# A change to a kernel

A Trainium2 kernel in Tile for eight cores. Each change is traced through the code before it is run; then its result is given, and at the end why.

## The inputs

From the reference program:

~~~python
kernel_name = 'mk_seq_postln_d1_jaxref_r8_13f5da'
~~~

The reference program's inputs, by name, type and shape, before any split over the cores:

~~~text
L0_attn_hidden_states: bfloat16 [2, 512, 512]
L0_attn_w_in: bfloat16 [1284, 512]
L0_attn_conv_w: bfloat16 [768, 4]
L0_attn_conv_b: bfloat16 [768]
L0_attn_A_log: bfloat16 [4]
L0_attn_D: bfloat16 [4]
L0_attn_dt_bias: bfloat16 [4]
L0_attn_w_out: bfloat16 [512, 512]
L0_attn_ln1_w: bfloat16 [512]
L0_attn_ln2_w: bfloat16 [512]
L0_attn_gate_w: bfloat16 [1792, 512]
L0_attn_up_w: bfloat16 [1792, 512]
L0_attn_down_w: bfloat16 [512, 1792]
L0_ffn_w_gate: bfloat16 [8, 170, 64]
L0_ffn_w_up: bfloat16 [8, 170, 64]
L0_ffn_w_down: bfloat16 [8, 64, 170]
~~~

## The kernel

This version passes the check below.

~~~python
from contextlib import ExitStack
import numpy as np
import concourse.bass as bass
import concourse.tile as tile
from concourse import mybir
from concourse.libnrt import ArmIdentity
from concourse.replica_groups import get_dma_mask_from_physical
F32 = mybir.dt.float32
BF16 = mybir.dt.bfloat16
ALU = mybir.AluOpType
ACT = mybir.ActivationFunctionType
EPS = 1e-5
_TRIPLES = [(1, 2, 3), (1, 4, 5), (1, 7, 6), (2, 4, 6), (2, 5, 7), (3, 4, 7), (3, 6, 5)]
def _oct_signs():
    s = np.zeros((8, 8, 8))
    s[0, 0, 0] = 1.0
    for i in range(1, 8):
        s[0, i, i] = 1.0
        s[i, 0, i] = 1.0
        s[i, i, 0] = -1.0
    for a, b, c in _TRIPLES:
        for x, y, z in ((a, b, c), (b, c, a), (c, a, b)):
            s[x, y, z] = 1.0
            s[y, x, z] = -1.0
    return [[int(s[i ^ k, i, k]) for k in range(8)] for i in range(8)]
SIGN = _oct_signs()
ARRIVALS = (1, 2, 4, 3, 5, 6, 7)
SG = ((1, 1), (1, -1), (-1, 1), (-1, -1))
def input_shard_spec():
    return {}
def kernel(tc, ins, outs):
    nc = tc.nc
    P = "L0_attn_"
    ins = {k: v[tuple(slice(None) for _ in v.shape)] for k, v in ins.items()}
    out_d = outs[0][:, :, :].flatten_outer_dims()
    x_d = ins[P + "hidden_states"].flatten_outer_dims()
    w_in = ins[P + "w_in"]
    HV = (slice(0, 256), slice(256, 512))
    with (
        nc.allow_low_precision(reason="bf16 operands, f32 accumulation"),
        nc.allow_non_contiguous_dma(reason="small parameter vectors"),
        tc.sbuf_pool(name="w", bufs=1) as wp,
        tc.sbuf_pool(name="act", bufs=1) as ap,
        tc.psum_pool(name="ps", bufs=8) as pp,
        ExitStack() as ctx,
    ):
        def ps(name, dt=F32):
            return pp.tile([128, 512 if dt == F32 else 1024], dt, name=name, tag="b")
        def mm(out, lhsT, rhs, start, stop, **kw):
            nc.tensor.matmul(out, lhsT=lhsT, rhs=rhs, start=start, stop=stop, **kw)
        def ts(out, in0, s1, op0=ALU.mult, s2=None, op1=None, eng=None):
            kw = {} if op1 is None else {"op1": op1}
            (eng or nc.vector).tensor_scalar(out=out, in0=in0, scalar1=s1, scalar2=s2, op0=op0, **kw)
        def tt(out, in0, in1, op, eng=None):
            (eng or nc.vector).tensor_tensor(out=out, in0=in0, in1=in1, op=op)
        def rsqrt(out, a, b):
            tt(out, a, b, ALU.add, eng=nc.gpsimd)
            tt(out, out, nhalf[:], ALU.pow, eng=nc.gpsimd)
        def stt(out, in0, scalar, in1, op0, op1, **kw):
            nc.vector.scalar_tensor_tensor(out=out, in0=in0, scalar=scalar, in1=in1, op0=op0, op1=op1, **kw)
        def act(out, in_, func, **kw):
            nc.scalar.activation(out=out, in_=in_, func=func, **kw)
        ctx.enter_context(tc.manual_schedule(engines={
            mybir.EngineType.PE, mybir.EngineType.Activation, mybir.EngineType.DVE, mybir.EngineType.Pool,
            mybir.EngineType.SP}))
        LNEXP = "natural_log_exp_and_others"
        nc.scalar.preload_act_table_set(LNEXP)
        wbx = wp.tile([128, 4, 256], BF16, name="wbx")
        xs = [ap.tile([128, 512], BF16, name=f"x{s}") for s in range(4)]
        for arm in tc.SwitchCoreId([mybir.EngineType.Activation, mybir.EngineType.Pool], n=128):
            for s, eng in ((3, nc.scalar), (1, nc.gpsimd), (2, nc.scalar), (0, nc.gpsimd)):
                chunk = (arm.logical + s + 5) % 8
                eng.dma_start(out=xs[s][:], in_=x_d[chunk * 128:chunk * 128 + 128, :])
        ones = wp.tile([128, 128], BF16, name="ones")
        nc.vector.memset(ones[:], 1.0)
        par = {n: wp.tile([128, w], BF16, name="par" + n) for n, w in (("c", 512), ("1", 128), ("d", 512), ("2", 128), ("h", 12))}
        for n in ("1", "d", "c", "2", "h"):
            nc.vector.memset(par[n][:], 0.0)
        heat = wp.tile([128, 512], BF16, name="heat")
        nc.vector.memset(heat[:], 0.0)
        def warm(n, cols=512):
            heatp = ps("heatp")
            for _ in range(n):
                mm(heatp[:, 0:cols], ones[:], heat[:, 0:cols], True, True)
        ident = wp.tile([128, 128], BF16, name="ident")
        nc.gpsimd.affine_select(out=ident[:], in_=ones[:], pattern=[[-1, 128]], compare_op=ALU.is_equal,
                                fill=0.0, base=0, channel_multiplier=1)
        cw = wp.tile([128, 6, 4], BF16, name="cw")
        cb = wp.tile([128, 768], BF16, name="cb")
        half1 = wp.tile([128, 128], BF16, name="half1")
        hp = wp.tile([128, 3, 4], F32, name="hp")
        nc.vector.memset(half1[:], 0.5)
        nc.vector.memset(cb[:], 0.0)
        later = wp.tile([128, 128], BF16, name="later")
        tri = wp.tile([128, 128], BF16, name="tri")
        nc.gpsimd.dma_start(out=par["d"][0:4, :], in_=w_in[1280:1284, :])
        nc.gpsimd.dma_start(out=par["h"][0:1, 0:4], in_=ins[P + "dt_bias"].unsqueeze(0))
        og = wp.tile([80, 17, 64], BF16, name="og")
        ou = wp.tile([80, 17, 64], BF16, name="ou")
        od = wp.tile([128, 4, 170], BF16, name="od")
        def load_up(t, n, part, eng):
            rr = (slice(0, 9), slice(9, 17))[part]
            eng.dma_start(out=t[:, rr, :], in_=ins[n].rearrange("j (g r) d -> (j g) r d", r=17)[:, rr, :])
        def load_down(lo, eng):
            eng.dma_start(out=od[:, lo:lo + 2, :],
                                in_=ins["L0_ffn_w_down"].rearrange("k (q r) d -> (k q) r d", r=4)[:, lo:lo + 2, :])
        load_up(og, "L0_ffn_w_gate", 0, nc.scalar)
        nc.gpsimd.dma_start(out=par["h"][0:1, 4:8], in_=ins[P + "A_log"].unsqueeze(0))
        nc.gpsimd.dma_start(out=par["h"][0:1, 8:12], in_=ins[P + "D"].unsqueeze(0))
        load_up(og, "L0_ffn_w_gate", 1, nc.gpsimd)
        nc.gpsimd.dma_start(out=cb[0:1, :], in_=ins[P + "conv_b"].unsqueeze(0))
        nc.gpsimd.dma_start(out=par["2"][0:4, :], in_=ins[P + "ln2_w"].rearrange("(k p) -> k p", p=128))
        nc.gpsimd.affine_select(out=later[:], in_=ones[:], pattern=[[-1, 128]], compare_op=ALU.is_gt,
                                fill=0.0, base=0, channel_multiplier=1)
        nc.gpsimd.affine_select(out=tri[:], in_=ones[:], pattern=[[1, 128]], compare_op=ALU.is_ge,
                                fill=0.0, base=0, channel_multiplier=-1)
        diag = wp.tile([128, 24, 128], BF16, name="diag")
        cwf = cw[:].rearrange("p g j -> p (g j)")
        def diags(lo, hi):
            nc.gpsimd.affine_select(
                out=diag[:, lo:hi, :], in_=cwf[:, lo:hi].unsqueeze(2).to_broadcast([128, hi - lo, 128]),
                pattern=[[0, hi - lo], [-1, 128]], compare_op=ALU.is_equal, fill=0.0, base=0, channel_multiplier=1)
        wdt = wp.tile([128, 4, 4], BF16, name="wdt")
        wc = wp.tile([128, 4, 512], BF16, name="wc")
        wz = wp.tile([128, 4, 512], BF16, name="wz")
        wo = wp.tile([128, 4, 512], BF16, name="wo")
        nc.sync.dma_start(out=par["1"][0:4, :], in_=ins[P + "ln1_w"].rearrange("(k p) -> k p", p=128))
        nc.sync.dma_start_transpose(out=wbx[:], in_=w_in[512:768, :])
        nc.sync.dma_start(out=par["c"][0:6, :], in_=ins[P + "conv_w"].rearrange("(g p) j -> g (p j)", p=128))
        nc.sync.dma_start_transpose(out=wc[:], in_=w_in[768:1280, :])
        nc.sync.dma_start_transpose(out=wz[:], in_=w_in[0:512, :])
        nc.sync.dma_start_transpose(out=wo[:], in_=ins[P + "w_out"][:, :])
        GR = [(0, 4), (4, 3), (7, 4), (11, 3)]
        wg = [wp.tile([128, 4, 896], BF16, name=f"wg{i}") for i in range(2)]
        wu = wp.tile([128, 4, 1792], BF16, name="wu")
        wdq = []
        WD = (7, 5, 2)
        wd = [wp.tile([128, n, 512], BF16, name=f"wd{i}") for i, n in enumerate(WD)]
        for i in range(2):
            nc.sync.dma_start_transpose(out=wg[i][:], in_=ins[P + "gate_w"][i * 896:(i + 1) * 896, :])
        nc.sync.dma_start_transpose(out=wu[:], in_=ins[P + "up_w"][:, :])
        for i, c0 in enumerate((0, 7 * 128, 12 * 128)):
            nc.sync.dma_start_transpose(out=wd[i][:], in_=ins[P + "down_w"][:, c0:c0 + WD[i] * 128])
        for t, n in zip(wd, WD):
            wdq += [t[:, m, :] for m in range(n)]
        pv = nc.vector.partition_id()
        steps = wp.tile([128, 7], F32, name="steps")
        nc.vector.memset(steps[:, 0:3], 0.0)
        nc.vector.memset(steps[:, 3:7], 1.0)
        mask = wp.tile([128, 4], F32, name="mask")
        nc.vector.tensor_copy(out=mask[:], in_=steps[:, bass.ds(pv % 4, 4)])
        eps1 = wp.tile([128, 1], F32, name="eps1")
        nc.vector.memset(eps1[:], EPS)
        every = ap.tile([128, 8, 512], BF16, name="every")
        sums = ap.tile([128, 5], F32, name="sums")
        nc.vector.memset(sums[:], 0.0)
        negm = wp.tile([128, 128], BF16, name="negm")
        nc.vector.memset(negm[:], -1.0 / 512)
        onesf = wp.tile([128, 128], F32, name="onesf")
        nc.vector.memset(onesf[:], 1.0)
        sgn = wp.tile([128, 2], F32, name="sgn")
        nc.vector.memset(sgn[0:64, 0:1], 1.0)
        nc.vector.memset(sgn[64:128, 0:1], -1.0)
        nc.vector.memset(sgn[0:64, 1:2], -1.0)
        nc.vector.memset(sgn[64:128, 1:2], 1.0)
        xpre = ap.tile([128, 515], BF16, name="xpre")
        bpre = ap.tile([128, 515], BF16, name="bpre")
        cpre = ap.tile([128, 4, 131], BF16, name="cpre")
        nc.vector.memset(xpre[:, 0:3], 0.0)
        nc.vector.memset(bpre[:, 0:3], 0.0)
        Am = ap.tile([128, 8, 128], BF16, name="Am")
        Ar = ap.tile([128, 4, 128], BF16, name="Ar")
        odp = wp.tile([128, 4, 256], BF16, name="odp")
        ss = ap.tile([128, 4], F32, name="ss")
        r1 = ap.tile([128, 4], F32, name="r1")
        junk = ap.tile([128, 512], F32, name="junk")
        junkv = ap.tile([128, 512], BF16, name="junkv")
        dg = wp.tile([128, 4, 128], BF16, name="dg")
        xtp = {s: ps("xt_ps", BF16) for s in (1, 2)}
        own = ps("own_ps")
        xtp[0] = ps("xt_ps", BF16)
        warm(3)
        mones = wp.tile([128, 3, 128], BF16, name="mones")
        for s in range(3):
            ts(mones[:, s, :], ones[:], mask[:, s:s + 1])
        ln1f = wp.tile([128, 4], F32, name="ln1f")
        xT = ap.tile([128, 4, 515], BF16, name="xT")
        OWN = slice(387, 515)
        r3 = ap.tile([128, 1], F32, name="r3")
        nc.vector.memset(r1[:, 3:4], 1.0)
        def square(s):
            act(junk[:], xs[s][:], ACT.Square, accum_out=ss[:, s:s + 1])
        def rscale(out, lo, hi):
            act(out, ss[:, lo:hi], ACT.Ln, scale=1.0 / 512, bias=eps1[:])
            act(out, out, ACT.Exp, scale=-0.5)
        def plain_t(s):
            for k in range(4):
                nc.tensor.transpose(xtp[s][:, k * 128:(k + 1) * 128], xs[s][:, k * 128:(k + 1) * 128], ident[:])
        def by_ln1(out, in_):
            tt(out, in_, ln1f[:].unsqueeze(2).to_broadcast([128, 4, out.shape[2]]), ALU.mult)
        def evac(s):
            by_ln1(xT[:, :, s * 128:s * 128 + 128], xtp[s][:, 0:512].rearrange("p (k t) -> p k t", t=128))
        def project(s):
            rows = slice(s * 128, (s + 1) * 128)
            for g, t in ((0, xp), (1, bp)):
                for k in range(4):
                    mm(t[:, rows], wbx[:, k, g * 128:(g + 1) * 128],
                       xT[:, k, OWN if s == 3 else rows], k == 0, k == 3)
        square(3)
        rscale(r3[:], 3, 4)
        square(2)
        wdp = ps("wdp")
        mm(wdp[:, 16:20], par["1"][:], ident[:, 0:4], True, True)
        nc.vector.tensor_copy(out=ln1f[:], in_=wdp[:, 16:20])
        plain_t(1)
        evac(1)
        ts(dg[:, 3, :], ident[:], r3[:])
        warm(1, 256)
        plain_t(2)
        evac(2)
        nc.vector.tensor_copy(out=xT[:, :, 384:387], in_=xT[:, :, 381:384])
        plain_t(0)
        evac(0)
        for k in range(4):
            mm(own[:, k * 128:(k + 1) * 128], xs[3][:, k * 128:(k + 1) * 128], dg[:, 3, :], True, True)
        dtp = ps("dtp")
        xp, bp = ps("xp"), ps("bp")
        project(1)
        by_ln1(xT[:, :, OWN], own[:].rearrange("p (k t) -> p k t", t=128))
        cr = par["c"][:].rearrange("g (p j) -> g j p", j=4)
        for j in range(4):
            mm(wdp[:, 24 + j * 6:30 + j * 6], cr[:, j, :], ident[:, 0:6], True, True)
        for k in range(4):
            mm(wdp[:, k * 4:k * 4 + 4], par["d"][:, k * 128:(k + 1) * 128], ident[:, 0:4], True, True)
        square(1)
        square(0)
        nc.scalar.copy(out=wdt[:].rearrange("p k h -> p (k h)"), in_=wdp[:, 0:16])
        act(cw[:].rearrange("p g j -> p j g"), wdp[:, 24:48].rearrange("p (j g) -> p j g", j=4), ACT.Copy, scale=0.5)
        project(2)
        rscale(r1[:, 0:3], 0, 3)
        def dt_proj(s):
            for k in range(4):
                mm(dtp[:, s * 4:s * 4 + 4], xT[:, k, OWN if s == 3 else slice(s * 128, s * 128 + 128)], wdt[:, k, :], k == 0, k == 3)
        project(0)
        for s in range(3):
            dt_proj(s)
        project(3)
        dt_proj(3)
        act(dg[:, 0, :], ident[:], ACT.Copy, scale=r1[:, 0:1])
        for s in (1, 2):
            ts(dg[:, s, :], ident[:], r1[:, s:s + 1])
        nc.vector.memset(odp[:], 0.0)
        mm(wdp[:, 48:60], ones[:], par["h"][:], True, True)
        nc.scalar.copy(out=hp[:].rearrange("p n h -> p (n h)"), in_=wdp[:, 48:60])
        negA = wp.tile([128, 4], F32, name="negA")
        act(negA[:], hp[:, 1, :], ACT.Exp)
        load_up(ou, "L0_ffn_w_up", 0, nc.gpsimd)
        diags(0, 8)
        load_up(ou, "L0_ffn_w_up", 1, nc.gpsimd)
        diags(8, 16)
        nc.scalar.copy(out=xpre[:, 387:515], in_=xp[:, 384:512])
        nc.scalar.copy(out=bpre[:, 387:515], in_=bp[:, 384:512])
        rbp = ps("rbp")
        rb = ap.tile([128, 384], BF16, name="rb")
        v = ap.tile([128, 4, 4], F32, name="v")
        nv = ap.tile([128, 4, 4], F32, name="nv")
        dt = ap.tile([128, 4, 4], F32, name="dt")
        dtm = ap.tile([128, 4, 4], F32, name="dtm")
        a = ap.tile([128, 4, 4], F32, name="a")
        nA = wp.tile([128, 4, 4], F32, name="nA")
        ab = ap.tile([128, 16], BF16, name="ab")
        alo = ap.tile([128, 16], BF16, name="alo")
        af = a[:].rearrange("p s h -> p (s h)")
        tt(v[:], dtp[:, 0:16].rearrange("p (s h) -> p s h", s=4), r1[:].unsqueeze(2).to_broadcast([128, 4, 4]), ALU.mult)
        tt(v[:], v[:], hp[:, 0, :].unsqueeze(1).to_broadcast([128, 4, 4]), ALU.add)
        stt(nv[:], v[:], -1.0, v[:], ALU.mult, ALU.min)
        stt(nA[:], mask[:].unsqueeze(2).to_broadcast([128, 4, 4]), -1.0, negA[:].unsqueeze(1).to_broadcast([128, 4, 4]),
            ALU.mult, ALU.mult)
        for s in range(3):
            mm(rbp[:, s * 128:(s + 1) * 128], mones[:, s, :], dg[:, s, :], True, True)
        nc.scalar.copy(out=rb[:], in_=rbp[:, 0:384])
        cps = [ps("c_ps") for hh in range(2)]
        for hh in range(2):
            for h in range(2):
                for k in range(4):
                    hd_ = hh * 2 + h
                    mm(cps[hh][:, h * 131:(h + 1) * 131], wc[:, k, hd_ * 128:(hd_ + 1) * 128], xT[:, k, 384:515], k == 0, k == 3)
        tt(xpre[:, 3:387], xp[:, 0:384], rb[:], ALU.mult)
        act(nv[:], nv[:], ACT.Exp)
        act(nv[:], nv[:], ACT.Ln, bias=1.0)
        nc.scalar.preload_act_table_set("exp_and_others")
        stt(dt[:], v[:], 0.0, nv[:], ALU.max, ALU.add)
        tt(a[:], dt[:], nA[:], ALU.mult)
        aU = [ap.tile([128, 4, 128], BF16, name=f"aU{i}") for i in range(2)]
        nc.vector.tensor_copy(out=ab[:], in_=af)
        tt(alo[:], af, ab[:], ALU.subtract)
        for i, t in enumerate((ab, alo)):
            nc.gpsimd.affine_select(
                out=aU[i][:], in_=t[:, 12:16].unsqueeze(2).to_broadcast([128, 4, 128]),
                pattern=[[0, 4], [1, 128]], compare_op=ALU.is_ge, fill=0.0, base=0, channel_multiplier=-1)
        diags(16, 24)
        load_down(0, nc.gpsimd)
        dI = wp.tile([128, 4, 128], BF16, name="dI")
        nc.gpsimd.affine_select(
            out=dI[:], in_=hp[:, 2, :].unsqueeze(2).to_broadcast([128, 4, 128]),
            pattern=[[0, 4], [-1, 128]], compare_op=ALU.is_equal, fill=0.0, base=0, channel_multiplier=1)
        tt(bpre[:, 3:387], bp[:, 0:384], rb[:], ALU.mult)
        tt(dtm[:], dt[:], mask[:].unsqueeze(2).to_broadcast([128, 4, 4]), ALU.mult)
        for hh, cp in ((0, nc.vector.tensor_copy), (1, nc.scalar.copy)):
            c3 = cps[hh][:, 0:262].rearrange("p (h q) -> p h q", h=2)
            cp(out=cpre[:, 2 * hh:2 * hh + 2, 3:131], in_=c3[:, :, 3:131])
            tt(cpre[:, 2 * hh:2 * hh + 2, 0:3], c3[:, :, 0:3], rb[:, 381:384].unsqueeze(1).to_broadcast([128, 2, 3]), ALU.mult)
        sc = ap.tile([128, 3], F32, name="sc")
        tht = ap.tile([128, 6], F32, name="tht")
        sud = ap.tile([128, 1], F32, name="sud")
        isud = ap.tile([128, 1], F32, name="isud")
        raw = {n: wp.tile([128, w], BF16, name="raw" + n) for n, w in (("1", 1360), ("m", 512), ("r", 512))}
        low = {n: wp.tile([128, w], BF16, name="low" + n) for n, w in (("1", 1360), ("m", 512), ("r", 512))}
        nhalf = wp.tile([128, 1], F32, name="nhalf")
        nc.vector.memset(nhalf[:], -0.5)
        W1 = {sg: wp.tile([128, 4, 340], BF16, name=f"W1{n}") for n, sg in enumerate(SG)}
        Wm = {sg: wp.tile([128, 8, 64], BF16, name=f"Wm{n}") for n, sg in enumerate((1, -1))}
        Wr = {sg: wp.tile([128, 8, 64], BF16, name=f"Wr{n}") for n, sg in enumerate(SG)}
        def sum_parts():
            part = ap.tile([128, 3, 3], BF16, name="part")
            rest = ap.tile([128, 3], F32, name="rest")
            tt(sums[:, 0:1], sums[:, 0:1], sums[:, 3:4], ALU.add)
            nc.vector.tensor_copy(out=part[:, 0, :], in_=sums[:, 0:3])
            tt(rest[:], sums[:, 0:3], part[:, 0, :], ALU.subtract)
            nc.vector.tensor_copy(out=part[:, 1, :], in_=rest[:])
            tt(part[:, 2, :], rest[:], part[:, 1, :], ALU.subtract)
            return part
        def scales(part):
            tot = ps("tot")
            for i in range(3):
                mm(tot[:, 0:3], ones[:], part[:, i, :], i == 0, i == 2)
            ts(sc[:], tot[:, 0:3], 1.0 / 87040)
            ts(tht[:, 0:3], sc[:], 0.5)
            ts(tht[:, 3:6], sc[:], -0.5)
            tt(sud[:], sc[:, 1:2], sc[:, 2:3], ALU.mult)
            nc.vector.reciprocal(out=isud[:], in_=sud[:])
        def rows_down(lo, part):
            aa = slice(lo, lo + 2)
            wf = od[:, aa, :].rearrange("p a (g r) -> p a r g", r=17)
            cp = nc.gpsimd.tensor_copy
            if part == 0:
                cp(out=odp[:, aa, 0:120].rearrange("p a (r g) -> p a r g", g=10), in_=wf[:, :, 0:12, :])
                cp(out=odp[:, aa, 120:128], in_=wf[:, :, 12, 0:8])
            else:
                for o in (128, 192):
                    cp(out=odp[:, aa, o:o + 2], in_=wf[:, :, 12, 8:10])
                    cp(out=odp[:, aa, o + 2:o + 42].rearrange("p a (r g) -> p a r g", g=10), in_=wf[:, :, 13:17, :])
        def oct_up(c, o):
            w = (og, ou)[c][:].rearrange("p r d -> p (r d)")
            for t in range(9):
                n = 128 if t < 8 else 64
                nc.tensor.transpose(o[0:n, t * 80:t * 80 + 80], w[:, t * 128:t * 128 + n], ident[0:80, 0:80])
        def ev_up(c, o, j2, rp, ev):
            src = o[rp * 64:rp * 64 + 64, 0:720].rearrange("p (t a j g) -> p a t j g", t=9, a=4, j=2)[:, :, 0:9 - rp, j2, :]
            dst = raw["1"][j2 * 64:j2 * 64 + 64, :].rearrange("p (a c r g) -> p a c r g", a=4, c=2, g=10)[:, :, c, rp::2, :]
            ev(dst, src)
        def oct_down(dmr, blk):
            for a_ in range(4):
                o = blk * 512 + a_ * 128
                nc.tensor.transpose(dmr[:, o:o + 128], odp[:, a_, blk * 128:(blk + 1) * 128], ident[:])
        def ternary(out, n, c, view=None, eng=None):
            v = view or (lambda t: t)
            ts(v(low[n][:]), v(raw[n][:]), tht[:, 3 + c:4 + c], ALU.is_lt, eng=eng)
            ts(v(out), v(raw[n][:]), tht[:, c:c + 1], ALU.is_gt, eng=eng)
        def ev_act(o, i):
            nc.scalar.copy(out=o, in_=i)
        def ev_dve(o, i):
            nc.vector.tensor_copy(out=o, in_=i)
        def flat(t):
            return t[:].rearrange("p j d -> p (j d)")
        xt = ap.tile([128, 4, 128], BF16, name="xt")
        bt = ap.tile([128, 3, 128], BF16, name="bt")
        bT = ap.tile([128, 128], BF16, name="bT")
        cT = ap.tile([128, 512], BF16, name="cT")
        ln2row = wp.tile([128, 512], BF16, name="ln2row")
        for k in range(4):
            mm(rbp[:, k * 128:(k + 1) * 128], ident[:, k:k + 1].to_broadcast([128, 128]), par["2"][:], True, True)
        xcp = ps("xc_ps")
        for s in range(4):
            o = xcp[:, s * 128:(s + 1) * 128]
            for j in range(4):
                mm(o, xpre[:, s * 128 + j:s * 128 + j + 128], diag[:, j, :], j == 0, False)
            mm(o, half1[:], cb[:, 0:128], False, True)
        wsp = ps("wsp")
        for i, t in enumerate((ab, alo)):
            mm(wsp[:, 0:12], later[:], t[:, 0:12], i == 0, False)
            mm(wsp[:, 0:8], ones[:], t[:, 4:12], False, False)
            mm(wsp[:, 0:4], ones[:], t[:, 8:12], False, i == 1)
        segp = ps("segp")
        csp = ps("csp")
        aUf = [t[:].rearrange("p h q -> p (h q)") for t in aU]
        mm(segp[:], later[:], aUf[0], True, False)
        mm(segp[:], later[:], aUf[1], False, True)
        mm(csp[:], ones[:], aUf[0], True, False)
        mm(csp[:], ones[:], aUf[1], False, True)
        bcp = ps("bc_ps")
        o = bcp[:, 384:512]
        for j in range(4):
            mm(o, diag[:, 4 + j, :], bpre[:, 384 + j:512 + j], j == 0, False)
        mm(o, cb[:, 128:256], half1[:], False, True)
        for s in range(3):
            o = bcp[:, s * 128:(s + 1) * 128]
            for j in range(4):
                mm(o, bpre[:, s * 128 + j:s * 128 + j + 128], diag[:, 4 + j, :], j == 0, False)
            mm(o, half1[:], cb[:, 128:256], False, True)
        ccp = [ps("cc_ps") for _ in range(2)]
        for h in range(4):
            o = ccp[h // 2][:, (h % 2) * 128:(h % 2) * 128 + 128]
            for j in range(4):
                mm(o, diag[:, 8 + h * 4 + j, :], cpre[:, h, j:j + 128], j == 0, False)
            mm(o, cb[:, 256 + h * 128:384 + h * 128], half1[:], False, True)
        zt = [ps("z_ps") for _ in range(2)]
        def zproj(hs):
            for h in hs:
                for k in range(4):
                    mm(zt[h // 2][:, (h % 2) * 128:(h % 2) * 128 + 128], wz[:, k, h * 128:(h + 1) * 128], xT[:, k, OWN], k == 0, k == 3)
        wt = ap.tile([128, 12], F32, name="wt")
        L = ap.tile([128, 4, 128], BF16, name="L")
        Lf = L[:].rearrange("p h q -> p (h q)")
        E = ap.tile([128, 512], BF16, name="E")
        th = ap.tile([128, 512], F32, name="th")
        junkb = ap.tile([128, 1088], BF16, name="junkb")
        nc.vector.tensor_copy(out=ln2row[:], in_=rbp[:])
        act(th[:], xcp[:], ACT.Tanh)
        stt(xt[:].rearrange("p s c -> p (s c)"), th[:], 1.0, xcp[:], ALU.add, ALU.mult)
        act(wt[:], wsp[:, 0:12], ACT.Exp)
        tt(wt[:], wt[:], dtm[:].rearrange("p s h -> p (s h)")[:, 0:12], ALU.mult)
        xw = ap.tile([128, 3, 4, 128], BF16, name="xw")
        tt(xw[:, 0], xt[:, 0, :].unsqueeze(1).to_broadcast([128, 4, 128]),
           wt[:, 0:4].unsqueeze(2).to_broadcast([128, 4, 128]), ALU.mult, eng=nc.gpsimd)
        load_down(2, nc.gpsimd)
        act(Lf, segp[:], ACT.Exp)
        act(E[:], csp[:], ACT.Exp)
        nc.scalar.preload_act_table_set("silu_and_others")
        for s in (2, 1):
            for h in range(4):
                ts(xw[:, s, h, :], xt[:, s, :], wt[:, s * 4 + h:s * 4 + h + 1])
        act(bt[:].rearrange("p s c -> p (s c)"), bcp[:, 0:384], ACT.Silu, scale=2.0)
        act(bT[:], bcp[:, 384:512], ACT.Silu, scale=2.0)
        for h in range(4):
            stt(L[:, h, :], L[:, h, :], dt[:, 3, h:h + 1], tri[:], ALU.mult, ALU.mult)
        stp = ps("stp")
        cE = ap.tile([128, 512], BF16, name="cE")
        att = ap.tile([128, 512], BF16, name="att")
        prev = ap.tile([128, 512], BF16, name="prev")
        zs = ap.tile([128, 512], F32, name="zs")
        yz = ap.tile([128, 512], BF16, name="yz")
        gp = [ps("gp") for _ in range(2)]
        dIf = dI[:].rearrange("p h q -> p (h q)")
        def state(n, s):
            mm(stp[:], bt[:, s, :], xw[:, s, :, :].rearrange("p h c -> p (h c)"), n == 0, n == 2)
        state(0, 2)
        for i in range(2):
            act(cT[:, HV[i]], ccp[i][:, 0:256], ACT.Silu, scale=2.0)
            mm(gp[i][:, 0:256], bT[:], cT[:, HV[i]], True, True)
            state(i + 1, i)
        tt(cE[:, HV[0]], cT[:, HV[0]], E[:, HV[0]], ALU.mult)
        tt(att[:, HV[0]], gp[0][:, 0:256], Lf[:, HV[0]], ALU.mult)
        tt(cE[:, HV[1]], cT[:, HV[1]], E[:, HV[1]], ALU.mult)
        tt(att[:, HV[0]], att[:, HV[0]], dIf[:, HV[0]], ALU.add)
        tt(att[:, HV[1]], gp[1][:, 0:256], Lf[:, HV[1]], ALU.mult)
        tt(att[:, HV[1]], att[:, HV[1]], dIf[:, HV[1]], ALU.add)
        def og_sum(lo, hi, col):
            act(junkb[0:80, lo:hi], og[:].rearrange("p r d -> p (r d)")[:, lo:hi], ACT.Abs, accum_out=sums[0:80, col:col + 1])
        og_sum(0, 576, 0)
        nc.scalar.copy(out=prev[:], in_=stp[:])
        rows_down(0, 0)
        rows_down(0, 1)
        rows_down(2, 0)
        yp = gp
        hps = [ps("hps") for _ in range(2)]
        def gated(i):
            for h in (2 * i, 2 * i + 1):
                mm(yp[i][:, (h % 2) * 128:(h % 2) * 128 + 128], prev[:, h * 128:(h + 1) * 128], cE[:, h * 128:(h + 1) * 128],
                   h % 2 == 0, False)
            mm(yp[i][:, 0:256], xt[:, 3, :], att[:, HV[i]], False, True)
            for h in (2 * i, 2 * i + 1):
                c = slice(h * 128, h * 128 + 128)
                tt(yz[:, c], yp[i][:, (h % 2) * 128:(h % 2) * 128 + 128], zs[:, c], ALU.mult)
        zproj((0, 1))
        act(zs[:, HV[0]], zt[0][:, 0:256], ACT.Silu)
        og_sum(576, 1088, 3)
        zproj((2,))
        gated(0)
        zproj((3,))
        act(zs[:, HV[1]], zt[1][:, 0:256], ACT.Silu)
        gated(1)
        for i in range(2):
            mm(hps[i][:, 0:256], ident[:], xs[3][:, HV[i]], True, False)
        for i, h in ((0, 0), (1, 0), (0, 1), (1, 1), (0, 2), (0, 3), (1, 2), (1, 3)):
            mm(hps[i][:, 0:256], yz[:, h * 128:(h + 1) * 128], wo[:, h, HV[i]], False, h == 3)
        ssa = ap.tile([128, 2], F32, name="ssa")
        r2 = ap.tile([128, 1], F32, name="r2")
        h2 = ap.tile([128, 512], BF16, name="h2")
        root = float(512 ** -0.5)
        act(junk[:, HV[0]], hps[0][:, 0:256], ACT.Square, scale=root, accum_out=ssa[:, 0:1])
        act(junk[:, HV[1]], hps[1][:, 0:256], ACT.Square, scale=root, accum_out=ssa[:, 1:2])
        ts(ssa[:, 0:1], ssa[:, 0:1], EPS, ALU.add)
        for i in range(2):
            tt(h2[:, HV[i]], hps[i][:, 0:256], ln2row[:, HV[i]], ALU.mult)
        rsqrt(r2[:], ssa[:, 1:2], ssa[:, 0:1])
        rows_down(2, 1)
        dg2 = ap.tile([128, 128], BF16, name="dg2")
        h2T = ap.tile([128, 4, 128], BF16, name="h2T")
        h2p = [ps("h2_ps") for _ in range(2)]
        ots = [ps("ot_ps", BF16) for _ in range(2)]
        for c in range(2):
            oct_up(c, ots[c])
        for j2 in range(2):
            for rp in range(2):
                ev_up(0, ots[0], j2, rp, ev_act)
        ev_up(1, ots[1], 0, 0, ev_dve)
        ts(dg2[:], ident[:], r2[:])
        dmr = ps("dmr", BF16)
        oct_down(dmr, 0)
        dm, dr = dmr[:, 0:512], dmr[:, 512:1024]
        for i in range(2):
            mm(hps[i][:, 0:256], ident[:], xs[3][:, HV[i]], False, False, skip_group_check=True)
        for k in range(4):
            mm(h2p[k // 2][:, (k % 2) * 128:(k % 2) * 128 + 128], h2[:, k * 128:(k + 1) * 128], dg2[:], True, True)
        oct_down(dmr, 1)
        for k in range(4):
            (ev_dve, ev_act)[k // 2](h2T[:, k, :], h2p[k // 2][:, (k % 2) * 128:(k % 2) * 128 + 128])
        act(junkb[0:80, :], ou[:].rearrange("p r d -> p (r d)"), ACT.Abs, accum_out=sums[0:80, 1:2])
        ev_up(1, ots[1], 0, 1, ev_dve)
        ev_up(1, ots[1], 1, 0, ev_dve)
        ev_up(1, ots[1], 1, 1, ev_dve)
        mp = hps
        gts, uts, sgs, ams = [], [], [], []
        def mlp_half(i, gate):
            m0, n = GR[i]
            t = ps("g_ps" if gate else "u_ps")
            late = gate and i == 0
            order = [(m, k) for k in range(4) for m in range(m0, m0 + n)] if late else [(m, k) for m in range(m0, m0 + n) for k in range(4)]
            for m, k in order:
                w = wg[m // 7][:, k, (m % 7) * 128:(m % 7) * 128 + 128] if gate else wu[:, k, m * 128:(m + 1) * 128]
                mm(t[:, (m - m0) * 128:(m - m0 + 1) * 128], w, h2T[:, k, :], (m, k) == (m0, 0) if late else k == 0, k == 3,
                   skip_group_check=True)
            (gts if gate else uts).append(t)
        def mlp_down(blocks, hf):
            for q in blocks:
                i = max(g for g in range(4) if GR[g][0] <= q)
                m = q - GR[i][0]
                mm(mp[hf][:, 0:256], ams[i][:, m * 128:(m + 1) * 128], wdq[q][:, HV[hf]], False, q == 13,
                   skip_group_check=True)
        def mlp_act(i):
            n = GR[i][1] * 128
            sg = ap.tile([128, 512], F32, name="sg", bufs=4)
            act(sg[:, 0:n], gts[i][:, 0:n], ACT.Silu)
            sgs.append(sg)
        def mlp_mul(i):
            n = GR[i][1] * 128
            am = ap.tile([128, 512], BF16, name="am", bufs=4)
            tt(am[:, 0:n], uts[i][:, 0:n], sgs[i][:, 0:n], ALU.mult)
            ams.append(am)
        w1 = {sg: t[:].rearrange("p a c -> p (a c)") for sg, t in W1.items()}
        def ternary_up(c):
            ternary(w1[1, 1], "1", c, lambda t: t.rearrange("p (a c) -> p a c", a=4)[:, :, c * 170:(c + 1) * 170])
        mlp_half(0, True)
        mlp_act(0)
        act(junkb[:, 0:680], od[:].rearrange("p a d -> p (a d)"), ACT.Abs, accum_out=sums[:, 2:3])
        part = sum_parts()
        mlp_half(1, True)
        mlp_act(1)
        ev_act(raw["r"][0:64, :].rearrange("p (x r) -> p r x", r=4), dr[0:64, :].rearrange("p (r x) -> p r x", r=4))
        tv = dr[64:128, :].rearrange("p (r a b q) -> p r a b q", r=4, a=4, b=2)
        rv = raw["r"][64:128, :].rearrange("p (a b q r) -> p r a b q", r=4, a=4, b=2)
        for b in range(2):
            ev_act(rv[:, :, :, b, :], tv[:, :, :, 1 - b, :])
        nc.vector.memset(Ar[:], 0.0)
        mlp_half(2, True)
        mlp_act(2)
        ev_act(raw["m"][:].rearrange("p (x r) -> p r x", r=4), dm.rearrange("p (r x) -> p r x", r=4))
        mlp_half(3, True)
        mlp_act(3)
        scales(part)
        ternary(flat(Wr[1, 1]), "r", 2, eng=nc.gpsimd)
        tt(flat(Wr[1, 1]), flat(Wr[1, 1]), low["r"][:], ALU.subtract, eng=nc.gpsimd)
        ternary_up(0)
        mlp_half(0, False)
        mlp_mul(0)
        ternary_up(1)
        tt(w1[1, 1], w1[1, 1], low["1"][:], ALU.subtract)
        mlp_half(1, False)
        mlp_mul(1)
        act(w1[-1, 1], w1[1, 1], ACT.Copy, scale=sgn[:, 1:2])
        ts(w1[1, -1], w1[1, 1], sgn[:, 0:1])
        mlp_half(2, False)
        mlp_mul(2)
        act(w1[-1, -1], w1[1, 1], ACT.Copy, scale=-1.0)
        ternary(flat(Wm[1]), "m", 2)
        mlp_half(3, False)
        mlp_mul(3)
        tt(flat(Wm[1]), flat(Wm[1]), low["m"][:], ALU.subtract)
        ts(flat(Wm[-1]), flat(Wm[1]), -1.0)
        for lo, hi, hf in ((0, 7, 0), (0, 7, 1), (7, 12, 0), (7, 11, 1), (12, 14, 0), (11, 14, 1)):
            mlp_down(range(lo, hi), hf)
        def moments(name, halves):
            st = ap.tile([128, len(halves), 6], F32, name=name + "st")
            for i, part in enumerate(halves):
                nc.vector.bn_stats(out=st[:, i, :], in_=part)
            mv = ap.tile([128, 2], F32, name=name + "mv")
            nc.vector.bn_aggr(out=mv[:], in_=st[:].rearrange("p i s -> p (i s)"))
            return mv
        rs1 = ap.tile([128, 1], F32, name="rs1")
        scg = ap.tile([128, 1], F32, name="scg")
        unit = ap.tile([128, 1], F32, name="unit")
        unit2 = ap.tile([128, 1], F32, name="unit2")
        lnu = ap.tile([128, 1], F32, name="lnu")
        y = ap.tile([128, 512], BF16, name="y")
        xq = ap.tile([128, 512], BF16, name="xq")
        x2T = [ap.tile([128, 512], BF16, name=f"x2T{i}") for i in range(2)]
        x2p = [ps("x2_ps") for _ in range(2)]
        ysum = ap.tile([128, 2], F32, name="ysum")
        nd = ap.tile([128, 2, 128], BF16, name="nd")
        for i in range(2):
            act(y[:, HV[i]], mp[i][:, 0:256], ACT.Copy, accum_out=ysum[:, i:i + 1])
        l1st = ap.tile([128, 3, 6], F32, name="l1st")
        mv1 = ap.tile([128, 2], F32, name="mv1")
        def raw_half(i):
            for m in (2 * i, 2 * i + 1):
                mm(x2p[i][:, (m % 2) * 128:(m % 2) * 128 + 128], y[:, m * 128:(m + 1) * 128], ident[:], m == 0, False,
                   skip_group_check=True)
        def off_mean(n, i):
            mm(x2p[i][:, 0:256].rearrange("p (m t) -> p m t", m=2), negm[:], nd[:, n, :].unsqueeze(1).to_broadcast([128, 2, 128]),
               (n, i) == (0, 1), n == 1, skip_group_check=True)
        ts(nd[:, 0, :], ident[:], ysum[:, 0:1])
        nc.vector.bn_stats(out=l1st[:, 0, :], in_=mp[0][:, 0:128])
        ts(nd[:, 1, :], ident[:], ysum[:, 1:2])
        nc.vector.bn_stats(out=l1st[:, 1, :], in_=mp[0][:, 128:256])
        nc.vector.bn_stats(out=l1st[:, 2, :], in_=mp[1][:, 0:256])
        raw_half(0)
        off_mean(0, 0)
        off_mean(0, 1)
        raw_half(1)
        off_mean(1, 0)
        off_mean(1, 1)
        for m, ev in ((0, ev_dve), (2, ev_act), (3, ev_act)):
            ev(x2T[0][:, m * 128:m * 128 + 128], x2p[m // 2][:, (m % 2) * 128:(m % 2) * 128 + 128])
        nc.vector.bn_aggr(out=mv1[:], in_=l1st[:].rearrange("p i s -> p (i s)"))
        ev_dve(x2T[0][:, 128:256], x2p[0][:, 128:256])
        rsqrt(rs1[:], mv1[:, 1:2], eps1[:])
        tt(scg[:], rs1[:], sc[:, 0:1], ALU.mult, eng=nc.gpsimd)
        nc.gpsimd.tensor_copy(out=x2T[1][64:128, :], in_=x2T[0][0:64, :])
        nc.gpsimd.tensor_copy(out=x2T[1][0:64, :], in_=x2T[0][64:128, :])
        for i in range(2):
            ts(xq[:, HV[i]], mp[i][:, 0:256], mv1[:, 0:1], ALU.subtract, isud[:], ALU.mult)
        tt(unit[:], rs1[:], sud[:], ALU.mult, eng=nc.gpsimd)
        tt(unit2[:], unit[:], unit[:], ALU.mult, eng=nc.gpsimd)
        gu = {}
        amT = ap.tile([128, 8, 128], BF16, name="amT")
        arT = ap.tile([128, 4, 128], BF16, name="arT")
        fp = [ps("fp") for _ in range(3)]
        KS = ((0, 4), (4, 6), (6, 8))
        FC = [slice(64 * lo, 64 * hi) for lo, hi in KS]
        started = [False] * 3
        def gate_up(k, between=None):
            parts = ((0, 170), (170, 340)) if between else ((0, 340),)
            ts_ = [ps("gu_ps") for _ in parts]
            for t, (lo, hi) in zip(ts_, parts):
                for m in (0, 2, 1, 3):
                    i0, i1 = (2 * m, 2 * m + 1) if k % 2 == 0 else (2 * m + 1, 2 * m)
                    mm(t[:, lo:hi], x2T[k % 2][:, m * 128:(m + 1) * 128],
                       W1[SIGN[i0][k], SIGN[i1][k]][:, (i0 ^ k) // 2, lo:hi], m == 0, m == 3)
            t, t0 = ts_[-1], ts_[0]
            sg = ap.tile([128, 170], F32, name="osg", bufs=2)
            act(sg[:], t0[:, 0:170], ACT.Silu, scale=scg[:])
            if between:
                between()
            tt(Am[:, k, :], t[:, 170:298], sg[:, 0:128], ALU.mult)
            tt(Ar[:, k // 2, (k % 2) * 64:(k % 2) * 64 + 42], t[:, 298:340], sg[:, 128:170], ALU.mult)
        def trans(src, dst, evac):
            t = ps("at_ps", BF16)
            nc.tensor.transpose(t[:, 0:128], src, ident[:])
            evac(dst, t[:, 0:128])
        def down(lhs, w, last=False, hfs=(0, 1, 2)):
            for hf in hfs:
                lo, hi = KS[hf]
                for k in range(lo, hi):
                    mm(fp[hf][:, (k - lo) * 64:(k - lo) * 64 + 64], lhs, w(k), not started[hf], last and k == hi - 1,
                       skip_group_check=True)
                    started[hf] = True
        def residual():
            for t, c in zip(fp, FC):
                mm(t[:, 0:c.stop - c.start], ident[:], xq[:, c], False, False, skip_group_check=True)
        def down_main(i, hfs=(0, 1, 2)):
            down(amT[:, i, :], lambda k: Wm[SIGN[i][k]][:, i ^ k, :], hfs=hfs)
        def down_rem(m, last=False, hfs=(0, 1, 2)):
            down(arT[:, m, :], lambda k: Wr[SIGN[2 * m][k], SIGN[2 * m + 1][k]][:, (2 * m) ^ k, :], last, hfs)
        def tmain(k, evac=None):
            trans(Am[:, k, :], amT[:, k, :], evac or (ev_dve if k % 2 else ev_act))
        def trem(m, evac=ev_dve):
            trans(Ar[:, m, :], arT[:, m, :], evac)
        gate_up(0)
        gate_up(2)
        gate_up(4)
        tmain(0)
        gate_up(6)
        ts(flat(Wr[1, -1]), flat(Wr[1, 1]), sgn[:, 0:1])
        down_main(0)
        tmain(2)
        gate_up(1)
        ts(flat(Wr[-1, 1]), flat(Wr[1, 1]), sgn[:, 1:2])
        ts(flat(Wr[-1, -1]), flat(Wr[1, 1]), -1.0)
        down_main(2)
        tmain(4)
        gate_up(3)
        down_main(4)
        residual()
        tmain(6)
        gate_up(5)
        down_main(6)
        tmain(1)
        trem(0)
        gate_up(7, lambda: (tmain(3, ev_dve), trem(1, ev_dve)))
        down_main(1)
        down_rem(0)
        tmain(5, ev_dve)
        trem(2)
        nc.scalar.preload_act_table_set(LNEXP)
        act(lnu[:], unit[:], ACT.Ln)
        down_main(3)
        down_rem(1, hfs=(0,))
        tmain(7)
        trem(3)
        down_rem(1, hfs=(1, 2))
        for hf in range(3):
            down_main(5, hfs=(hf,))
            down_rem(2, hfs=(hf,))
            down_main(7, hfs=(hf,))
            down_rem(3, last=True, hfs=(hf,))
        mine = ap.tile([128, 512], BF16, name="mine")
        mv2 = moments("l2", [t[:, 0:c.stop - c.start] for t, c in zip(fp, FC)])
        rs2 = ap.tile([128, 1], F32, name="rs2")
        cen = ap.tile([128, 512], BF16, name="cen")
        late = ap.tile([128, 256], F32, name="late")
        for t, c in zip(fp[1:], FC[1:]):
            nc.scalar.copy(out=late[:, c.start - 256:c.stop - 256], in_=t[:, 0:128])
        act(rs2[:], mv2[:, 1:2], ACT.Ln, scale=unit2[:], bias=eps1[:])
        act(rs2[:], rs2[:], ACT.Exp, scale=-0.5, bias=lnu[:])
        ts(cen[:, 0:256], fp[0][:, 0:256], mv2[:, 0:1], ALU.subtract)
        ts(cen[:, 256:512], late[:], mv2[:, 0:1], ALU.subtract)
        ts(mine[:], cen[:], rs2[:])
        cores = {c.logical: c for c in (ArmIdentity(k, n=128) for k in range(128))}
        od_ = out_d.rearrange("(r p) f -> p r f", r=8)
        with tc.collective(replica_groups=[list(range(8))], shared_outs=[every[:]], sems=len(ARRIVALS)) as cc:
            for arm in tc.SwitchCoreId([mybir.EngineType.Pool, mybir.EngineType.SP, mybir.EngineType.Activation], n=128):
                rank = arm.logical % 8
                base = arm.logical - rank
                root = cores[base].pa
                masks = [get_dma_mask_from_physical(cores[base + q].pa.phys, root.phys) for q in range(8)]
                if rank:
                    cc.remote_dma(every[:, rank, :], mine[:], remote_sem=cc.sems[ARRIVALS.index(rank)], pid=root.pnc, routing_id=root.rid,
                                  dma_engine_mask=masks[rank])
                    continue
                cc.wait_entry_barrier(synchronizes=[])
                nc.sync.dma_start(out=od_[:, 0, :], in_=mine[:])
                for sem, q in zip(cc.sems, ARRIVALS):
                    cc.wait_inc(sem, masks[q].bit_count(), acquire=[every[:, q, :]])
                    (nc.scalar if q in (1, 4, 5, 7) else nc.sync).dma_start(out=od_[:, q, :], in_=every[:, q, :])
~~~

## The check

Each version is built for the chip and then run in the instruction-level simulator with its race detector on. The run must end, and the outputs must be finite and agree with the reference within bounds. A version can fail by a data race, a semaphore race, a deadlock, NaN or inf, wrong values, a read of memory that it has not written, or a refusal by the build. The simulator fills memory that was never written with NaN and refuses most reads of bytes that still belong to an earlier tile. Tile gives a tile its slot at its first write; tiles of one tag take their slots in the order in which the code first writes them, while other ready work may be reordered; a deadlock over slots is found when the kernel is built. The race detector takes semaphore waits and drains, with what follows from them, as order. Queue order serves between TensorE's matmuls and transposes, except in the row-tile case below; on another engine it does not order a compute instruction's write after an earlier compute instruction's read, whatever the distance. It also counts as data races, when nothing orders them, two engines on one PSUM bank and 32-partition quadrant, reads included; two matmuls from different row tiles of one tiling mode into one bank and quadrant; and two Pool instructions in which different Q7 cores both read or both write the same 16 partitions, the cores being counted from each operand's start partition. A wait on an engine's compute instruction covers its earlier compute instructions. Most reads of SBUF or PSUM bytes last written under another tensor's name are refused, padding included.

## Change 1, to the kernel above

~~~diff
--- before.py
+++ after.py
@@ -73,8 +73,8 @@
                 eng.dma_start(out=xs[s][:], in_=x_d[chunk * 128:chunk * 128 + 128, :])
         ones = wp.tile([128, 128], BF16, name="ones")
         nc.vector.memset(ones[:], 1.0)
-        par = {n: wp.tile([128, w], BF16, name="par" + n) for n, w in (("c", 512), ("1", 128), ("d", 512), ("2", 128), ("h", 12))}
-        for n in ("1", "d", "c", "2", "h"):
+        par = {n: wp.tile([128, w], BF16, name="par" + n) for n, w in (("c", 512), ("1", 128), ("d", 512), ("2", 128), ("b", 4), ("h", 8))}
+        for n in ("1", "d", "c", "b", "2", "h"):
             nc.vector.memset(par[n][:], 0.0)
         heat = wp.tile([128, 512], BF16, name="heat")
         nc.vector.memset(heat[:], 0.0)
@@ -94,7 +94,7 @@
         later = wp.tile([128, 128], BF16, name="later")
         tri = wp.tile([128, 128], BF16, name="tri")
         nc.gpsimd.dma_start(out=par["d"][0:4, :], in_=w_in[1280:1284, :])
-        nc.gpsimd.dma_start(out=par["h"][0:1, 0:4], in_=ins[P + "dt_bias"].unsqueeze(0))
+        nc.gpsimd.dma_start(out=par["b"][0:1, :], in_=ins[P + "dt_bias"].unsqueeze(0))
         og = wp.tile([80, 17, 64], BF16, name="og")
         ou = wp.tile([80, 17, 64], BF16, name="ou")
         od = wp.tile([128, 4, 170], BF16, name="od")
@@ -105,8 +105,8 @@
             eng.dma_start(out=od[:, lo:lo + 2, :],
                                 in_=ins["L0_ffn_w_down"].rearrange("k (q r) d -> (k q) r d", r=4)[:, lo:lo + 2, :])
         load_up(og, "L0_ffn_w_gate", 0, nc.scalar)
-        nc.gpsimd.dma_start(out=par["h"][0:1, 4:8], in_=ins[P + "A_log"].unsqueeze(0))
-        nc.gpsimd.dma_start(out=par["h"][0:1, 8:12], in_=ins[P + "D"].unsqueeze(0))
+        nc.gpsimd.dma_start(out=par["h"][0:1, 0:4], in_=ins[P + "A_log"].unsqueeze(0))
+        nc.gpsimd.dma_start(out=par["h"][0:1, 4:8], in_=ins[P + "D"].unsqueeze(0))
         load_up(og, "L0_ffn_w_gate", 1, nc.gpsimd)
         nc.gpsimd.dma_start(out=cb[0:1, :], in_=ins[P + "conv_b"].unsqueeze(0))
         nc.gpsimd.dma_start(out=par["2"][0:4, :], in_=ins[P + "ln2_w"].rearrange("(k p) -> k p", p=128))
@@ -232,9 +232,11 @@
             mm(wdp[:, 24 + j * 6:30 + j * 6], cr[:, j, :], ident[:, 0:6], True, True)
         for k in range(4):
             mm(wdp[:, k * 4:k * 4 + 4], par["d"][:, k * 128:(k + 1) * 128], ident[:, 0:4], True, True)
+        mm(wdp[:, 48:52], ones[:], par["b"][:], True, True)
         square(1)
         square(0)
         nc.scalar.copy(out=wdt[:].rearrange("p k h -> p (k h)"), in_=wdp[:, 0:16])
+        nc.scalar.copy(out=hp[:, 0, :], in_=wdp[:, 48:52])
         act(cw[:].rearrange("p g j -> p j g"), wdp[:, 24:48].rearrange("p (j g) -> p j g", j=4), ACT.Copy, scale=0.5)
         project(2)
         rscale(r1[:, 0:3], 0, 3)
@@ -250,10 +252,7 @@
         for s in (1, 2):
             ts(dg[:, s, :], ident[:], r1[:, s:s + 1])
         nc.vector.memset(odp[:], 0.0)
-        mm(wdp[:, 48:60], ones[:], par["h"][:], True, True)
-        nc.scalar.copy(out=hp[:].rearrange("p n h -> p (n h)"), in_=wdp[:, 48:60])
         negA = wp.tile([128, 4], F32, name="negA")
-        act(negA[:], hp[:, 1, :], ACT.Exp)
         load_up(ou, "L0_ffn_w_up", 0, nc.gpsimd)
         diags(0, 8)
         load_up(ou, "L0_ffn_w_up", 1, nc.gpsimd)
@@ -274,10 +273,9 @@
         tt(v[:], dtp[:, 0:16].rearrange("p (s h) -> p s h", s=4), r1[:].unsqueeze(2).to_broadcast([128, 4, 4]), ALU.mult)
         tt(v[:], v[:], hp[:, 0, :].unsqueeze(1).to_broadcast([128, 4, 4]), ALU.add)
         stt(nv[:], v[:], -1.0, v[:], ALU.mult, ALU.min)
-        stt(nA[:], mask[:].unsqueeze(2).to_broadcast([128, 4, 4]), -1.0, negA[:].unsqueeze(1).to_broadcast([128, 4, 4]),
-            ALU.mult, ALU.mult)
         for s in range(3):
             mm(rbp[:, s * 128:(s + 1) * 128], mones[:, s, :], dg[:, s, :], True, True)
+        mm(wdp[:, 52:60], ones[:], par["h"][:], True, True)
         nc.scalar.copy(out=rb[:], in_=rbp[:, 0:384])
         cps = [ps("c_ps") for hh in range(2)]
         for hh in range(2):
@@ -286,7 +284,10 @@
                     hd_ = hh * 2 + h
                     mm(cps[hh][:, h * 131:(h + 1) * 131], wc[:, k, hd_ * 128:(hd_ + 1) * 128], xT[:, k, 384:515], k == 0, k == 3)
         tt(xpre[:, 3:387], xp[:, 0:384], rb[:], ALU.mult)
+        stt(nA[:], mask[:].unsqueeze(2).to_broadcast([128, 4, 4]), -1.0, negA[:].unsqueeze(1).to_broadcast([128, 4, 4]),
+            ALU.mult, ALU.mult)
         act(nv[:], nv[:], ACT.Exp)
+        act(negA[:], wdp[:, 52:56], ACT.Exp)
         act(nv[:], nv[:], ACT.Ln, bias=1.0)
         nc.scalar.preload_act_table_set("exp_and_others")
         stt(dt[:], v[:], 0.0, nv[:], ALU.max, ALU.add)
@@ -298,6 +299,7 @@
             nc.gpsimd.affine_select(
                 out=aU[i][:], in_=t[:, 12:16].unsqueeze(2).to_broadcast([128, 4, 128]),
                 pattern=[[0, 4], [1, 128]], compare_op=ALU.is_ge, fill=0.0, base=0, channel_multiplier=-1)
+        nc.vector.tensor_copy(out=hp[:, 2, :], in_=wdp[:, 56:60])
         diags(16, 24)
         load_down(0, nc.gpsimd)
         dI = wp.tile([128, 4, 128], BF16, name="dI")
~~~

### Trace

**Step 1. Hunks in order.**
- Hunk 1: `par` gains `"b"` [128, 4], and `"h"` shrinks to [128, 8]. The memset loop covers `"b"`.
- Hunk 2: the `dt_bias` DMA goes to `par["b"][0:1, :]`.
- Hunk 3: `A_log` goes to `par["h"][0:1, 0:4]` and `D` to columns 4:8.
- Hunk 4: a new matmul writes `wdp[:, 48:52]`, and an ACT copy writes `hp[:, 0, :]`.
- Hunk 5: the old matmul to `wdp[:, 48:60]`, the copy of all of `hp`, and `act(negA[:], hp[:, 1, :], ACT.Exp)` go.
- Hunk 6: the `nA` `stt` leaves its place, and `mm(wdp[:, 52:60], ...)` is added after the `rbp` matmuls.
- Hunk 7: after `tt(xpre...)`, the `stt` for `nA` is placed. Then come `act(nv..., Exp)` and the new `act(negA[:], wdp[:, 52:56], ACT.Exp)`.
- Hunk 8: a DVE copy writes `hp[:, 2, :]` from `wdp[:, 56:60]`, ahead of `dI`.

**Step 2. Parameter tiles.** Is every row that the matmul reads written? `par["b"][:]` is [128, 4]. The memset fills all of it, then the DMA fills row 0 with four values. `par["h"][:]` is [128, 8]; the memset fills it and the two DMAs fill row 0, columns 0:4 and 4:8. No access names column 8 or above. Both matmuls contract with `ones`, K = 128, so each output row equals the row-0 values. Tile orders memset before DMA before matmul, since these are traced in that order under one name. This place is sound.

**Step 3. Shapes and columns of `wdp`.** The matmul `mm(wdp[:, 48:52], ones[:], par["b"][:])` gives N = 4. `mm(wdp[:, 52:60], ones[:], par["h"][:])` gives N = 8, with 52:56 holding A_log and 56:60 holding D. Earlier columns are 0:16 (wdt), 16:20 (ln1), and 24:48 (conv), so no overlap arises. Each uses start True and stop True. The PSUM page of the Trainium skill says that such a start clears the written-bits of the whole 2 KiB bank but not the data. Could a group in `wdp` be broken by that? Every group there is a single matmul, so no later addition depends on a bit. Data in 24:48 and 0:16 survives.

**Step 4. Bank conflicts on `wdp`.** The PE write of 52:60 may fall near ACT's reads of 0:16, 48:52 and 24:48, and the later ACT read of 52:56 near the DVE read of 56:60. All name one tile, and Tile serialises same-bank pairs of two engines within a tensor. The DVE copy of `hp[:, 2, :]` is traced after the ACT Exp, so it waits for it. The collision closes there.

**Step 5. PSUM slots.** `wdp` used to end at the `hp` copy, before `rbp`. It now lives until the hunk 8 copy. First writes by tag "b" in between: `rbp`, `c_ps` 0, `c_ps` 1. Live at the second `c_ps`: `wdp`, `xp`, `bp`, `dtp`, `rbp`, `c_ps` 0, `c_ps` 1, seven of eight. With none of them released, `xcp` would be the eighth. `wsp` then needs a release. The last accesses of `xp` (`tt(xpre...)`), `dtp` (`tt(v...)`) and `wdp` are all traced earlier and need nothing from `wsp`. There is no cycle.

**Step 6. `hp` readers.** `tt(v[:], v[:], hp[:, 0, :]...)` is traced after the ACT copy in hunk 4. `dI` reads `hp[:, 2, :]` after the DVE copy of hunk 8. `hp[:, 1, :]` is no longer written; does anyone read it? The only reader was the removed `act(negA[:], hp[:, 1, :], ...)`. So `hp` is in order. Its operands are F32 in SBUF from F32 PSUM, legal on both engines.

**Step 7. `negA`.** Who writes it before its reader? The tile is declared by `negA = wp.tile([128, 4], F32, name="negA")`, with no memset. The accesses in traced order are now:
- `stt(nA[:], mask[:]..., -1.0, negA[:].unsqueeze(1).to_broadcast([128, 4, 4]), ALU.mult, ALU.mult)` on DVE, a read.
- `act(nv[:], nv[:], ACT.Exp)` on ACT.
- `act(negA[:], wdp[:, 52:56], ACT.Exp)` on ACT, the first and only write.

Before the change the write stood well ahead of the read. Does another line supply these 16 bytes per partition earlier? The name `negA` occurs nowhere else. Could Tile attach the read to the later write? Dependencies come from the access history at each traced instruction. At the `stt` the history holds no write, so no read-after-write edge exists. The later `act` gets a write-after-read edge instead, so it must follow the `stt`. The wrong order is therefore enforced rather than merely possible.

**Step 8. Consequence of the read.** The tile has no slot at the time of the read, because a slot comes at the first write, and its bytes were never written under this name. `wp` has bufs=1 and this is the sole `negA`, so no older copy of the value exists. The check refuses a read of unwritten memory. If the read were let through, NaN would enter `nA`, then `a` through `tt(a[:], dt[:], nA[:], ALU.mult)`, then `ab`, `aU`, `segp` and the output. The refusal of the read comes first. Whether the slot logic instead reports a stall at build for a tile read before any write is not shown by the printed lines.

**Step 9. Remaining places.** The Exp of `negA` sits between Exp and Ln of `nv`, with the LNEXP set active and the switch to `exp_and_others` after it, so the table is right. The DVE copy of D adds no hazard to `alo` or `aU`. SBUF growth is a few bytes per partition, too small to sum.

**Step 10. Weighing.** Parameter split, columns, bank sharing and slot lifetime all hold. One fault stands, certain on every schedule: the `stt` for `nA` reads `negA` before its only writer. The forecast is a read of never-written memory. NaN on the way, or a build-time stall over the unslotted tile, are lesser alternatives.

Verdict before the run: it reads memory that it has not written, or goes out of bounds (chance of passing: 2 in 100).

### Result

The version read memory that it had not written, or went out of bounds.

~~~text
concourse.bass_interp.WorkerFailure: Worker process crashed during simulation: 1 (exit code 1), 2 (exit code 1), 3 (exit code 1), 4 (exit code 1), 5 (exit code 1), 6 (exit code 1), 7 (exit code 1), 8 (exit code 1)
Worker 1 raised RuntimeError: Attempt to read data for sbuf tensor negA_838 (id: 62) accessed memory that's uninitialized
(The other workers' errors are in this exception's `raised`, and on stderr.)
~~~

## Trying a fix

Steps 7 and 8 found this fault: the message's sbuf tensor negA_838 is `negA`, read by the moved `nA` `stt` before its Exp from `wdp[:, 52:56]`. The repair must trace that read after the Exp and before `tt(a[:], dt[:], nA[:], ALU.mult)`.

~~~diff
--- before.py
+++ after.py
@@ -285,8 +285,8 @@
                     mm(cps[hh][:, h * 131:(h + 1) * 131], wc[:, k, hd_ * 128:(hd_ + 1) * 128], xT[:, k, 384:515], k == 0, k == 3)
         tt(xpre[:, 3:387], xp[:, 0:384], rb[:], ALU.mult)
+        act(nv[:], nv[:], ACT.Exp)
+        act(negA[:], wdp[:, 52:56], ACT.Exp)
         stt(nA[:], mask[:].unsqueeze(2).to_broadcast([128, 4, 4]), -1.0, negA[:].unsqueeze(1).to_broadcast([128, 4, 4]),
             ALU.mult, ALU.mult)
-        act(nv[:], nv[:], ACT.Exp)
-        act(negA[:], wdp[:, 52:56], ACT.Exp)
         act(nv[:], nv[:], ACT.Ln, bias=1.0)
         nc.scalar.preload_act_table_set("exp_and_others")
~~~

The `stt` now waits for the ACT write of `negA`, and `nA` is still written before `a` reads it. The Exp needs only `nv` and the earlier matmul to `wdp`, so no wait runs in a circle. The longer life of `wdp` leaves at most eight slots in use at `xcp`, and every release needed by `wsp` is traced before it. A hidden second fault is possible but unlikely. Chance of passing: 94 in 100.

The patched version passed the check.

The run confirms that the reordered lines pass the whole check; the patched version was not run on a chip. The patch cures the fault and keeps every hunk of the change, since the new places of the matmuls, the Exp and the D copy stand. It gives up only the `stt`'s place ahead of the Exp, and the next DVE `stt`, for `dt`, waits for the later Ln anyway. No other printed place needs mending.

## Why change 1 failed

Tile takes dependencies from the accesses already recorded, so a read traced before a tile's only write has no producer to wait for, and the later write is ordered behind it. Before the change, `act(negA[:], hp[:, 1, :], ACT.Exp)` was traced ahead of the `stt` and gave it that producer.

A chip would be harmed too (not run): the Vector engine would multiply `mask` by whatever the SBUF bytes held. `nA` scales `a`, which feeds the decay terms, so the results would be wrong, possibly without an error.

The trace in hindsight. Step 7 decided it, by listing the accesses of `negA` in traced order.

Step 8 left open whether the build would stall over a tile read before any write. The message names an allocated `sbuf tensor` with an id, and the read was attempted in the simulator, so the build did not stall and the read had an address.

Step 9 says "SBUF growth is a few bytes per partition". Recounted, the payload does not grow: 12 bf16 columns, 24 bytes, became 4 plus 8 columns, again 24. Tile pads each tile to a multiple of 32 bytes per partition, so one padded tile became two and the growth is 32 bytes.

The patched version keeps the `wdp` sharing and slot use of steps 3 to 5, and it passes.

To carry over. When a change moves a producer or a consumer of a tile, list that tile's accesses in written order and check that the bytes of each read are written before it. Tile will not reorder a later write in front of an earlier-traced read.
